# A change to a kernel

A Trainium2 kernel in raw Bass. Each change is traced through the code before it is run; then its result is given, and at the end why.

## The inputs

From the reference program:

~~~python
kernel_name = 'mk_decoder_preln_d1_seqx_r8_9f9217'
~~~

The reference program's inputs, by name, type and shape:

~~~text
x: float32 [128, 64, 128]
ctx_1024: float32 [128, 64, 128]
mask_Bx1xSxS2_bf0: bool [128, 1, 64, 64]
L0_attn_qkv_w: float32 [384, 128]
L0_attn_qkv_b: float32 [384]
L0_attn_out_w: float32 [128, 128]
L0_attn_out_b: float32 [128]
L0_xattn_wq_w: float32 [128, 128]
L0_xattn_wq_b: float32 [128]
L0_xattn_wk_w: float32 [128, 128]
L0_xattn_wk_b: float32 [128]
L0_xattn_wv_w: float32 [128, 128]
L0_xattn_wv_b: float32 [128]
L0_xattn_wo_w: float32 [128, 128]
L0_xattn_wo_b: float32 [128]
L0_xattn_ln_g: float32 [128]
L0_xattn_ln_b: float32 [128]
L0_ffn_centroids: float32 [8, 128]
L0_ffn_ln_g: float32 [8, 128]
L0_ffn_ln_b: float32 [8, 128]
L0_ffn_w1: float32 [8, 512, 128]
L0_ffn_b1: float32 [8, 512]
L0_ffn_w2: float32 [8, 128, 512]
L0_ffn_b2: float32 [8, 128]
~~~

## The kernel

This version passes the check below. Parts that the changes do not touch are left out, as marked.

~~~python
from contextlib import ExitStack
import numpy as np
import concourse.bass as bass
from concourse import mybir
FP32 = mybir.dt.float32
F32R = mybir.dt.float32r
BF16 = mybir.dt.bfloat16
I32 = mybir.dt.int32
U32 = mybir.dt.uint32
ALU = mybir.AluOpType
ACT = mybir.ActivationFunctionType
AX = mybir.AxisListType
P = 128
D = 128
H, HD = 16, 8
SQ = 64
J = 2
TG = J * P
E, F = 8, 512
FC = F // P
EPS = 1e-5
NEG = -1.0e30
RB = 12
ROW = 136
C_M, C_V, C_RS, C_A, C_R, C_C, C_AL, C_ID = range(D, D + 8)
class Steps:
    def __init__(self, sem, names, total):
        self.sem, self.names, self.next, self.total = sem, names.split(), 0, total
    def at(self, n, name):
        if isinstance(n, int):
            n = min(n, self.total - 1)
        return n * len(self.names) + (self.names.index(name) + 1)
    def done(self, name):
        assert self.names[self.next] == name, (self.names[self.next], name)
        self.next = (self.next + 1) % len(self.names)
        return self.sem, 1
class Stage:
    def __init__(self, name, pieces, total, sem):
        self.piece = {}
        for p in pieces.split("|"):
            steps = Steps(sem(f"{name}_{p.split()[0]}"), p, total)
            self.piece.update({step: steps for step in p.split()})
    def done(self, name):
        return self.piece[name].done(name)
class Group:
    def __init__(self, c, it=None):
        self.c, self.it = c, it
        self.n = c if it is None else it * 2 + c
        self.half = c // 2 if it is None else it + c // 2
        self.par = c % 2
    def back(self, k):
        return Group(self.c - k, self.it)
    def within(self, total):
        return self.it is not None or 0 <= self.c < total
class Block:
    def __init__(self, c, it=None, step=0):
        self.c, self.it, self.step = c, it, step
        self.n = c if it is None else it * step + c
        self.half = c // 2 if it is None else it * (step // 2) + c // 2
        self.quarter = c // 4 if it is None else it * (step // 4) + c // 4
        self.turn = c // RB if it is None or step < RB else it * (step // RB) + c // RB
    def within(self, total):
        return self.it is not None or 0 <= self.c < total
    def on(self, k):
        return Block(self.c + k, self.it, self.step)
class Waits:
    passed = None
def wait_for(eng, sem, v, alone=False):
    if not isinstance(v, int):
        eng.wait_ge(sem, v)
        if alone or eng.engine in (mybir.EngineType.Pool, mybir.EngineType.SP):
            eng.sem_inc(Waits.passed, 1)
    elif v > 0:
        eng.wait_ge(sem, v)
def wait(eng, steps, n, name, alone=False):
    if isinstance(steps, Stage):
        steps = steps.piece[name]
    wait_for(eng, steps.sem, steps.at(n, name), alone)
def wait_dma(eng, sems, g, count=1):
    wait_for(eng, sems[g.par], (g.half + 1) * (16 * count))
def decoder_kernel(nc, x, ctx, mask, wself, wcross, bcol, brow, cent, w1t, lngb, b1c, w2t, b2r,
                   consts, negq, negk, padc, out):
    NB = x.shape[0]
    T = NB * SQ
    NT = T // P
    NG = NT // J
    CAP = T + P
    NBLK = NT + E - 1
# ... lines 89 to 95 left out
    rows = nc.dram_tensor("expert_rows", [E * CAP + P, ROW], FP32, kind="Internal").ap()
    es = ExitStack()
    with es:
        def sb(name, shape, dt=FP32):
            return es.enter_context(nc.sbuf_tensor(name, shape, dt))
        def two(name, shape, dt=FP32):
            return [sb(f"{name}_{i}", shape, dt) for i in range(2)]
        def sem(name):
            return es.enter_context(nc.semaphore(name))
        ws = sb("ws", [P, 6, D])
        WQP, WKP, WV, WO = (ws[:, i, :] for i in (1, 3, 4, 5))
        wcx = sb("wcx", [P, 4 * D + E])
        wc = wcx[:, 0:4 * D].rearrange("p (i d) -> p i d", i=4)
        WOX = wcx[:, 3 * D:4 * D + E]
# ... lines 110 to 232 left out
        used_0 = sb("used_0", [P, 1])
        cum = sb("cum", [P, E])
        geb = sb("geb", [P, NBLK, E])
        gnb = sb("gnb", [P, NBLK, E])
        bex = sb("bex", [P, NBLK])
        bst = sb("bst", [P, NBLK])
        bti = sb("bti", [P, 2, NBLK], I32)
        pri = sb("pri", [P, E], I32)
        padt = sb("padt", [P, ROW])
        rb = [sb(f"rb{i}", [P, ROW]) for i in range(RB)]
        tok_i = sb("tok_i", [P, NT], I32)
        xh = two("xh", [P, D])
        bs = [sb(f"bs{i}", [P, D]) for i in range(RB)]
        xhT = two("xhT", [P, P])
        w1b = two("w1b", [P, F])
        hT = two("hT", [P, FC, P])
        yb = two("yb", [P, D])
        yo = [sb(f"yo{i}", [P, D]) for i in range(4)]
        quad = es.enter_context(nc.psum_tensor("quad", [P, 4, 512], FP32))
        side = es.enter_context(nc.psum_tensor("side", [P, 4, 512], FP32))
        bank = [quad[:, i, :] for i in range(4)] + [side[:, i, :] for i in range(4)]
        M = bank[0:2]
        YB = bank[4:6]
        HT = [bank[2:4], bank[6:8]]
        def XT(b):
            return bank[0] if b.c < SHARED else bank[b.c % 2]
        def stage_steps(name, pieces):
            return Stage(name, pieces, NG, sem)
        pe_f = stage_steps("pe_front", "xT | QK | V")
        pe_s = stage_steps("pe_scores_for_max", "s0 s1 s2 s3 | m")
        pe_a = stage_steps("pe_attention", "s0 s1 s2 s3 | p0 | p1")
        pe_t = stage_steps("pe_cross", "cT | out | KV | xT | gram | Q2 | A | o2")
        pe_r = stage_steps("pe_route", "rank")
        ac_l = stage_steps("act_norm_x", "n")
        ac_f = stage_steps("act_front", "xT | V0 V1 | hi")
        ac_a = stage_steps("act_exp", "e0 | e1")
        ac_t = stage_steps("act_cross", "cT | kv | n | xT | Q2 | A | s0 s1")
        ac_r = stage_steps("act_route", "id | ea al1 | neg | ab")
        ac_v = stage_steps("act_variances", "eL | eT nT | eU | eR eR2")
        dv_l = stage_steps("dve_norm_x", "b0 b1 a0 a1")
        dv_f = stage_steps("dve_front", "q1 q2 k1 k2 | sh")
        dv_s = stage_steps("dve_maxima", "m0 | m1")
        ac_s = stage_steps("act_maxima", "x")
        dv_a = stage_steps("dve_attention", "ot | rd | tr")
        dv_t = stage_steps("dve_cross", "x1 | b0 b1 a0 a1 | mt | y1")
        dv_r = stage_steps("dve_route", "w0 w1 | b0 b1 a0 a1 | af | g | i0 i1 | f | o | al | tot | pr | sl | si")
        po_l = stage_steps("pool_norm_x", "pow")
        po_f = stage_steps("pool_front", "qk | lo")
        po_a = stage_steps("pool_attention", "n0 n1")
        po_t = stage_steps("pool_cross", "pow mr | x1b | std pow2 | zg")
        po_r = stage_steps("pool_route", "pow | R mr | z")
        d_x = [sem(f"dma_x{i}") for i in range(2)]
        d_xr = [sem(f"dma_x_again{i}") for i in range(2)]
        d_c = [sem(f"dma_ctx{i}") for i in range(2)]
        d_by = [sem(f"dma_by_head{i}") for i in range(2)]
        d_s = [sem(f"dma_scatter{i}") for i in range(2)]
        d_ident = sem("dma_identity")
        d_wself = sem("dma_self_weights")
        d_rope = sem("dma_rotation")
        d_const = sem("dma_constants")
        d_bias = sem("dma_biases_and_cross_weights")
        d_late = sem("dma_late_constants")
        d_mask = sem("dma_mask")
        d_weights = sem("dma_ffn_weights")
        d_pad = sem("dma_pad_rows")
        s_vec = sem("setup_vector")
        s_pe = sem("setup_tensor")
        s_centre = sem("setup_centred_weights")
        s_tab = sem("block_table")
        s_part = sem("setup_output_bias")
        s_kv = sem("setup_key_value_bias")
        s_mean = sem("setup_row_means")
        s_gain = sem("setup_routing_weights")
        s_turn = sem("setup_turned_weights")
        s_clear = sem("setup_cleared_heads")
        s_masks = sem("setup_scalar_masks")
        s_pads = sem("pad_rows_known")
        s_padt = sem("pad_row_numbers")
        s_zero = sem("setup_vector_zeros")
        s_pool = sem("setup_pool")
        s_mask = sem("setup_mask")
        s_chain = sem("block_table_chain")
        s_early = sem("early_block_table_chain")
        d_rb = [sem(f"dma_rows{i}") for i in range(RB)]
        d_o = [sem(f"dma_out{i}") for i in range(4)]
        ffn = {k: Steps(sem(f"ffn_{k}"), k, NBLK) for k in
               ("pe_xT", "pe_h", "pe_y", "act_xT", "act_w1", "act_relu", "dve_xh", "dve_relu",
                "dve_yb", "dve_yo", "act_base")}
        Waits.passed = sem("waits_passed")
        def wait_b(eng, kind, n):
            wait(eng, ffn[kind], n, kind)
        def wait_rows(eng, b):
            wait_for(eng, d_rb[b.c % RB], (b.turn + 1) * 16)
        def wait_out(eng, b):
            wait_for(eng, d_o[b.c % 4], b.quarter * 16)
        block = es.enter_context(nc.Block())
        DEPTH = 8
        FIRST, TOTAL = DEPTH + 2, NG + DEPTH
        SHARED = 28
        def stage(g, back, op, *args):
            if g.back(back).within(NG):
                op(g.back(back), *args)
        def rounds(one, count, early=None):
            for i in range(count):
                one(Group(i))
                if early:
                    early(i)
        BANK = {
            "max_scores0": bank[0],
            "max_scores1": bank[1],
            "max_scores2": bank[2],
            "max_scores3": bank[3],
            "ctx_turned": bank[4],
            "x_turned": bank[5],
            "values": bank[7],
            "x1_turned": bank[6],
            "cross_keys_values": bank[4],
            "ranks": bank[6],
            "queries_keys": bank[5],
            "cross_queries": bank[7],
            "max_rows": bank[6],
            "scores0": bank[0],
            "scores1": bank[1],
            "scores2": bank[2],
            "scores3": bank[3],
            "projected": bank[4],
            "attended": bank[7],
            "values_keys0": bank[5],
            "values_keys1": bank[6],
            "cross_output": bank[4],
            "weighted": bank[7],
        }
        MOVED = {"ranks": NG - 3, "projected": NG - 1, "attended": NG - 2, "x1_turned": NG - 2,
                 "cross_queries": NG - 2, "cross_output": NG - 2}
        def at(use, g):
            return bank[1] if use in MOVED and g.n >= MOVED[use] else BANK[use]
        N_CONST, N_BIAS, N_LATE, N_WEIGHTS, N_ROPE = 3, 10, 4, 2 * E, 10
        LOAD_AT, WEIGHTS_AT = 4, 10
        KV_READY, OUT_READY, KV_WHOLE, OUT_WHOLE = 8, 9, 3, 4
        CT = 2
        SETUP = bank[4]
        EARLY_AT = (NG - 5, NG - 2, NG - 1, NG, NG + 1, NG + 2)
        def first(eng, g, sem_, count):
            if g.n == 0:
                eng.wait_ge(sem_, count)
        @block.sync
        def _(sp):
            i1 = 4 * SQ + D + P
            def late_loads(i):
                if i == 0:
                    for dst, src in ((cf[:, i1:cf.shape[1]], consts[:, i1:cf.shape[1]]), (nqf[:, :], negq),
                                     (nkf[:, :], negk)):
                        sp.dma_start(dst, src).then_inc(d_const, 16)
                if i == 1:
                    for dst, src in ((br[:, :, :].rearrange("p a d -> p (a d)"), brow.partition_broadcast(P)),
                                     (wc, wcross), (cT, cent),
                                     *[(ln_c[:, r:r + 1], brow[(r + 1) * D:(r + 2) * D].rearrange("(d o) -> d o", o=1))
                                       for r in range(3)]):
                        sp.dma_start(dst, src).then_inc(d_bias, 16)
                    for q in range(4):
                        sp.dma_start(wop[32 * q:32 * q + 32, :],
                                     wself.rearrange("(r i d) a n -> i a r d n", r=4, i=4)[q, 5, :, :, :]
                                     ).then_inc(d_bias, 16)
                k = i - LOAD_AT
                if k == 0:
                    sp.dma_start(mk[:, :, :], m_rows).then_inc(d_mask, 16)
                    for dst, src in ((gb[:, :, :], lngb), (b1[:, :, :], b1c), (padt[:, :], padc)):
                        sp.dma_start(dst, src).then_inc(d_late, 16)
                    sp.dma_start(b2[:, :, :].rearrange("p e d -> p (e d)"),
                                 b2r.partition_broadcast(P)).then_inc(d_late, 16)
                k = i - WEIGHTS_AT
                if 0 <= k < 2 * E:
                    part = slice(k // 2, k // 2 + 1)
                    if k % 2 == 0:
                        sp.dma_start(w1[:, part, :], w1t[:, part, :]).then_inc(d_weights, 16)
                    else:
                        sp.dma_start(w2[:, part, :, :], w2t[:, part, :, :]).then_inc(d_weights, 16)
            def load_x(g):
                wait(sp, ac_l, g.n - 2, "n")
                sp.dma_start(xin[g.par][:, :, :],
                             x_rows[bass.ds(g.n * TG, TG), :].rearrange("(j p) d -> p j d", j=J)
                             ).then_inc(d_x[g.par], 16)
            def load_again(g):
                wait(sp, dv_t, g.n - 2, "x1")
                sp.dma_start(xr[g.par][:, :, :],
                             x_rows[bass.ds(g.n * TG, TG), :].rearrange("(j p) d -> p j d", j=J)
                             ).then_inc(d_xr[g.par], 16)
            def load_ctx(g):
                wait(sp, pe_t, g.n - 2, "cT")
                sp.dma_start(cin[g.par][:, :, :],
                             c_rows[bass.ds(g.n * TG, TG), :].rearrange("(j p) d -> p j d", j=J)
                             ).then_inc(d_c[g.par], 16)
            def by_head(g):
                first(sp, g, s_clear, 2)
                wait(sp, pe_s, g.n - 2, "s3")
                wait(sp, pe_a, g.n - 2, "s3")
                wait(sp, po_f, g.n, "qk")
                for i in range(4):
                    sp.dma_start(ex[g.par][i:P:4, i, :, :], qk[g.par][i:P:4, :, :]).then_inc(d_by[g.par], 16)
            def one(g):
                stage(g, 4, load_again)
                stage(g, 0, load_x)
                stage(g, 1, by_head)
                stage(g, 0, load_ctx)
            rounds(one, NG + 4, early=late_loads)
            sp.wait_ge(s_padt, 1)
            sp.dma_start(rows[E * CAP:E * CAP + P, :], padt[:, :]).then_inc(d_pad, 16)
            def fetch(b):
                if b.c >= RB:
                    wait_out(sp, b.on(4 - RB))
                wait_b(sp, "dve_yo", b.n - RB)
                at = nc.sync.value_load(bti[0:1, 1, bass.ds(b.n, 1)], min_val=0, max_val=E * CAP)
                sp.dma_start(rb[b.c % RB][:, :], rows[bass.ds(at, P), :]).then_inc(d_rb[b.c % RB], 16)
            sp.wait_ge(s_tab, 1)
            sp.wait_ge(d_s[0], 16 * J * ((GT + 1) // 2))
            sp.wait_ge(d_s[1], 16 * J * (GT // 2))
            for c in range(NB1 - 4):
                fetch(Block(c))
            sp.wait_ge(s_pads, 1)
            for e in range(E):
                at = nc.sync.value_load(pri[0:1, e:e + 1], min_val=0, max_val=(e + 1) * CAP - P)
                sp.dma_start(rows[bass.ds(at, P), :], padt[:, :]).then_inc(d_pad, 16)
            for c in range(NB1 - 4, NB1):
                fetch(Block(c))
            sp.wait_ge(d_pad, 16 * (E + 1))
            sp.wait_ge(s_tab, 2)
            sp.wait_ge(d_s[0], 16 * J * ((NG + 1) // 2))
            sp.wait_ge(d_s[1], 16 * J * (NG // 2))
            for c in range(NB1, NBLK):
                fetch(Block(c))
            for i in range(4):
                sp.wait_ge(d_o[i], 16 * ((NBLK - i + 3) // 4))
        @block.tensor
        def _(pe):
            mm, tr = nc.tensor.matmul, nc.tensor.transpose
            pe.wait_ge(d_wself, 16)
            pe.wait_ge(s_pool, 1)
            mm(M[0][:, 0:3 * D].rearrange("p (a d) -> p a d", d=D), mean_m[:, :], ws[:, 0:5:2, :], start=True, stop=True
               ).then_inc(s_pe, 1)
            pe.wait_ge(d_ident, 16)
            BEFORE = {
                "max_scores0": [(ac_a, "e0", -1), (dv_s, "m0", -1)],
                "max_scores1": [(ac_a, "e0", -1), (dv_s, "m0", -1)],
                "max_scores2": [(ac_a, "e1", -1), (dv_s, "m1", -1)],
                "max_scores3": [(ac_a, "e1", -1), (dv_s, "m1", -1)],
                "ctx_turned": [(dv_t, "y1", -3), (dv_t, "x1", -2), (ac_t, "kv", -1), (ac_t, "cT", -1)],
                "x_turned": [(dv_t, "mt", -3), (dv_f, "k2", -1), (ac_f, "xT", -1)],
                "values": [(dv_a, "ot", -2), (ac_t, "A", -4), (ac_t, "Q2", -4), (ac_f, "V1", -1)],
                "x1_turned": [(dv_t, "mt", 1), (ac_s, "x", 1), (dv_r, "tot", -3), (ac_t, "xT", -1)],
                "cross_keys_values": [(ac_t, "cT", 0), (dv_t, "y1", -3), (dv_t, "x1", -2), (ac_t, "kv", -1)],
                "ranks": [(ac_t, "xT", 2), (dv_t, "mt", 3), (ac_s, "x", 3), (dv_r, "tot", -1)],
                "queries_keys": [(ac_f, "xT", 0), (dv_t, "mt", -3), (dv_f, "k2", -1)],
                "cross_queries": [(ac_f, "V1", 3), (dv_a, "ot", 1), (ac_t, "A", -1), (ac_t, "Q2", -1)],
                "max_rows": [(dv_r, "tot", -4), (ac_t, "xT", -2), (dv_t, "mt", -1), (ac_s, "x", -1)],
                "scores0": [(dv_s, "m0", 0), (ac_a, "e0", -1)],
                "scores1": [(dv_s, "m0", 0), (ac_a, "e0", -1)],
                "scores2": [(dv_s, "m1", 0), (ac_a, "e1", -1)],
                "scores3": [(dv_s, "m1", 0), (ac_a, "e1", -1)],
                "projected": [(ac_t, "kv", 1), (ac_t, "cT", 1), (dv_t, "y1", -2), (dv_t, "x1", -1)],
                "attended": [(ac_t, "Q2", 0), (ac_f, "V1", 3), (dv_a, "ot", 1), (ac_t, "A", -1)],
                "values_keys0": [(dv_f, "k2", 2), (ac_f, "xT", 2), (dv_t, "mt", -1)],
                "values_keys1": [(ac_s, "x", 0), (dv_r, "tot", -4), (ac_t, "xT", -2), (dv_t, "mt", -1)],
                "cross_output": [(dv_t, "x1", 1), (ac_t, "kv", 2), (ac_t, "cT", 2), (dv_t, "y1", -1)],
                "weighted": [(ac_t, "A", -2), (ac_t, "Q2", -2), (ac_f, "V1", 1), (dv_a, "ot", -1)],
            }
            DRAIN = {
                ("x1_turned", -2): (ac_a, "e0", -1),
                ("cross_queries", -2): (ac_t, "xT", -2),
                ("attended", -2): (ac_t, "Q2", -2),
                ("cross_output", -2): (ac_t, "A", -2),
                ("projected", -1): (dv_t, "y1", -2),
                ("ranks", -3): (dv_t, "x1", -1),
                ("x1_turned", -1): (dv_r, "tot", -3),
                ("cross_queries", -1): (ac_t, "xT", -1),
                ("attended", -1): (ac_t, "Q2", -1),
                ("cross_output", -1): (ac_t, "A", -1),
                ("ranks", -2): (dv_t, "y1", -1),
                ("ranks", -1): (dv_r, "tot", -2),
            }
            setup = {"bank": None}
            def free(g, use):
                if (use, g.n - NG) in DRAIN:
                    stage, name, n = DRAIN[use, g.n - NG]
                    wait(pe, stage, NG + n, name)
                    return
                if setup["bank"] is not None and BANK[use] is setup["bank"]:
                    pe.wait_ge(s_part, 1)
                    setup["bank"] = None
                for stage, name, ahead in BEFORE[use] if g.n < FIRST or g.n >= NG - FIRST else BEFORE[use][:1]:
                    wait(pe, stage, g.n + ahead, name)
            def constants():
                pe.wait_ge(d_bias, 16 * N_BIAS)
                pe.wait_ge(s_masks, 1)
                to = SETUP
                mm(to[:, 0:D], bvx[:, :], WO, start=True, stop=True)
                mm(to[:, D:2 * D], mean_m[:, :], wc[:, 0, :], start=True, stop=True)
                mm(to[:, 2 * D:2 * D + E], mean_m[:, :], cT, start=True, stop=True).then_inc(s_pe, 1)
                setup["bank"] = to
            def x_turned(g):
                wait(pe, ac_l, g.n, "n")
                free(g, "x_turned")
                for j in range(J):
                    last = tr(BANK["x_turned"][:, j * P:(j + 1) * P], xn[g.par][:, j, :], identf)
                last.then_inc(*pe_f.done("xT"))
            def queries_keys(g):
                first(pe, g, s_centre, 1)
                wait(pe, ac_f, g.n, "xT")
                free(g, "queries_keys")
                for i, w in enumerate((WQP, WKP)):
                    last = mm(BANK["queries_keys"][:, i * TG:(i + 1) * TG], w, xT[g.par][:, :], start=True, stop=True)
                last.then_inc(*pe_f.done("QK"))
                if g.n == 1:
                    constants()
            def values(g):
                first(pe, g, s_centre, 1)
                wait(pe, ac_f, g.n, "xT")
                free(g, "values")
                for j in range(J):
                    last = mm(BANK["values"][:, j * D:(j + 1) * D], xT[g.par][:, j * P:(j + 1) * P], WV,
                              start=True, stop=True)
                last.then_inc(*pe_f.done("V"))
            def max_scores(g):
                first(pe, g, s_zero, 4)
                first(pe, g, s_masks, 1)
                for r_ in range(4):
                    free(g, f"max_scores{r_}")
                for h_ in range(2):
                    for r_ in range(4):
                        strip = slice(32 * r_, 32 * r_ + 32)
                        mm(quad[:, r_, :].rearrange("p (x k) -> p x k", k=SQ)[:, :, 32 * h_:32 * h_ + 32],
                           row_q[strip, h_, :, :].rearrange("p b q -> p (b q)"),
                           late_k[strip, :].unsqueeze(1).broadcast_to((32, 4 * J, 32)),
                           start=h_ == 0, stop=False, tile_position=(32 * r_, 0))
                wait_dma(pe, d_by, g, 4)
                for j in range(J):
                    for b in range(2):
                        own = slice((2 * j + b) * SQ, (2 * j + b + 1) * SQ)
                        for r_ in range(4):
                            strip = slice(32 * r_, 32 * r_ + 32)
                            last = mm(quad[64 * b:64 * b + 64, r_, 256 * j:256 * j + 256],
                                      qk[g.par][strip, 0, own], ex[g.par][strip, :, 1, own],
                                      start=False, stop=j == J - 1, tile_position=(32 * r_, 64 * b))
                            if j == J - 1 and b == 1:
                                last.then_inc(*pe_s.done(f"s{r_}"))
            def max_rows(g):
                first(pe, g, s_zero, 4)
                wait(pe, ac_f, g.n, "hi")
                wait(pe, po_f, g.n, "lo")
                free(g, "max_rows")
                for j in range(J):
                    for b in range(2):
                        last = mm(BANK["max_rows"][:, j * SQ:(j + 1) * SQ],
                                  mt[g.par][:, b, j, :, :].rearrange("p r c -> p (r c)"),
                                  ident_b[:, 64 * b:64 * b + 64], start=j == 0 and b == 0, stop=j == J - 1 and b == 1)
                last.then_inc(*pe_s.done("m"))
            def scores(g):
                first(pe, g, s_vec, 1)
                first(pe, g, s_masks, 1)
                for r_ in range(4):
                    free(g, f"scores{r_}")
                wait_dma(pe, d_by, g, 4)
                for j in range(J):
                    for b in range(2):
                        own = slice((2 * j + b) * SQ, (2 * j + b + 1) * SQ)
                        for r_ in range(4):
                            strip = slice(32 * r_, 32 * r_ + 32)
                            mm(quad[64 * b:64 * b + 64, r_, 256 * j:256 * j + 256],
                               qk[g.par][strip, 1, own], ex[g.par][strip, :, 0, own],
                               start=j == 0, stop=False, tile_position=(32 * r_, 64 * b))
                for h_ in range(2):
                    for r_ in range(4):
                        strip = slice(32 * r_, 32 * r_ + 32)
                        mm(quad[:, r_, :].rearrange("p (x q) -> p x q", q=SQ)[:, :, 32 * h_:32 * h_ + 32],
                           row_kk[strip, h_, :, :].rearrange("p b k -> p (b k)"),
                           early_q[strip, :].unsqueeze(1).broadcast_to((32, 4 * J, 32)),
                           start=False, stop=False, tile_position=(32 * r_, 0))
                wait(pe, ac_s, g.n, "x")
                for i in range(4):
                    for r_ in range(4):
                        strip = slice(32 * r_, 32 * r_ + 32)
                        last = mm(quad[:, r_, :].rearrange("p (j i q) -> p j i q", j=J, i=4)[:, :, i, :],
                                  pick[strip, i, :, :].rearrange("p b k -> p (b k)"),
                                  shift[g.par][strip, :].rearrange("p (j q) -> p j q", j=J),
                                  start=False, stop=i == 3, tile_position=(32 * r_, 0))
                        if i == 3:
                            last.then_inc(*pe_a.done(f"s{r_}"))
            def weighted(g, h_):
                wait(pe, ac_a, g.n, f"e{h_}")
                if h_ == 0:
                    wait(pe, ac_f, g.n, "V1")
                    free(g, "weighted")
                to = BANK["weighted"].rearrange("p (j a r q) -> p j a r q", j=J, a=2, r=4)
                for r_ in (2 * h_, 2 * h_ + 1):
                    for j in range(J):
                        for i in range(4):
                            last = mm(to[32 * i:32 * i + 32, j, :, r_, :], vau[g.par][:, j, 4 * r_ + i, :],
                                      prob[g.par][:, r_, (4 * j + i) * SQ:(4 * j + i + 1) * SQ],
                                      start=True, stop=True, tile_position=(0, 32 * i))
                last.then_inc(*pe_a.done(f"p{h_}"))
            def ctx_turned(g):
                wait_dma(pe, d_c, g)
                free(g, "ctx_turned")
                if g.n == CT:
                    pe.wait_ge(s_gain, 3)
# ... lines 637 to 658 left out
            def x1_turned(g):
                wait(pe, ac_t, g.n, "n")
                free(g, "x1_turned")
                if g.n == 0:
                    wait(pe, ac_t, CT, "cT")
                    mm(at("x1_turned", g)[:, TG:TG + E], woT[:, :], gc[:, 0:E], start=True, stop=True)
                for j in range(J):
                    last = tr(at("x1_turned", g)[:, j * P:(j + 1) * P], xn1[g.par][:, j, 0:D], identf)
                last.then_inc(*pe_t.done("xT"))
# ... lines 668 to 683 left out
            def cross_queries(g):
                first(pe, g, s_part, 1)
                wait(pe, ac_t, g.n, "xT")
                free(g, "cross_queries")
                mm(at("cross_queries", g)[:, 0:TG], wc[:, 0, :], xT1[g.par][:, :], start=True, stop=True
                   ).then_inc(*pe_t.done("Q2"))
# ... lines 690 to 714 left out
            def cross_output(g):
                free(g, "cross_output")
                W = D + 3 * E
# ... lines 718 to 744 left out
            def one(g):
                stage(g, 4, max_scores)
                stage(g, 4, ctx_turned)
                stage(g, 2, x_turned)
                stage(g, 3, values)
                stage(g, 6, x1_turned)
                stage(g, 4, cross_keys_values)
                stage(g, 8, ranks)
                stage(g, 2, queries_keys)
                stage(g, 6, cross_queries)
                stage(g, 4, max_rows)
                stage(g, 4, scores)
                stage(g, 5, projected)
                stage(g, 6, attended)
                stage(g, 4, values_keys)
                stage(g, 6, cross_output)
                stage(g, 4, weighted, 0)
                stage(g, 4, weighted, 1)
            def expert(b):
                if b.c == NB1:
                    pe.wait_ge(s_tab, 2)
                return nc.tensor.value_load(bti[0:1, 0, bass.ds(b.n, 1)], min_val=0, max_val=E - 1)
            def transposed(b):
                if b.c == 0:
                    wait(pe, ac_a, NG - 1, "e0")
                if 0 < b.c <= SHARED:
                    wait_b(pe, "act_xT", b.n - 1)
                if b.c == SHARED + 1:
                    wait(pe, dv_r, NG - 1, "tot")
                wait_b(pe, "dve_xh", b.n)
                tr(XT(b)[:, 0:P], xh[b.c % 2][:, :], identf).then_inc(*ffn["pe_xT"].done("pe_xT"))
# ... lines 776 to 862 left out
            def norm_x(g):
                wait(ac, pe_f, g.n - 2, "xT")
                wait(ac, po_l, g.n, "pow")
                for j in range(J):
                    last = act(xn[g.par][:, j, :], xin[g.par][:, j, :], ACT.Copy, scale=rs["L"][g.par][:, j:j + 1])
                last.then_inc(*ac_l.done("n"))
            def x_turned(g):
                wait(ac, pe_f, g.n - 2, "QK")
                wait(ac, pe_f, g.n - 2, "V")
                wait(ac, pe_f, g.n, "xT")
                cp(xT[g.par][:, :], BANK["x_turned"][:, 0:TG]).then_inc(*ac_f.done("xT"))
                if g.n == 1:
                    masks()
            def values(g):
                first(ac, g, s_pool, 2)
                wait(ac, pe_a, g.n - 2, "p1")
                wait(ac, pe_f, g.n, "V")
                for b in range(2):
                    cp(vau[g.par][64 * b:64 * b + 64, :, :, 16 * b:16 * b + HD],
                       BANK["values"][64 * b:64 * b + 64, 0:TG].rearrange("p (j h d) -> p j h d", j=J, h=H)
                       ).then_inc(*ac_f.done(f"V{b}"))
            def max_by_head(g):
                wait(ac, pe_a, g.n - 2, "s3")
                wait(ac, pe_s, g.n, "m")
                cp(shift[g.par][:, :], BANK["max_rows"][:, 0:J * SQ]).then_inc(*ac_s.done("x"))
# ... lines 888 to 897 left out
            def exp(g, h_):
                wait(ac, pe_a, g.n - 2, f"p{h_}")
                wait(ac, pe_a, g.n, f"s{2 * h_ + 1}")
                act(prob[g.par][:, 2 * h_:2 * h_ + 2, :], quad[:, 2 * h_:2 * h_ + 2, :], ACT.Exp
                    ).then_inc(*ac_a.done(f"e{h_}"))
            def ctx_turned(g):
                wait(ac, pe_t, g.n - 2, "KV")
                wait(ac, pe_t, g.n, "cT")
                if g.n == CT:
                    cp(woT[:, :], BANK["ctx_turned"][:, TG:TG + P])
                    act(kr, BANK["ctx_turned"][:, TG + P:TG + P + 3 * E], ACT.Copy, scale=float(D)
                        ).then_inc(s_turn, 1)
                cp(cxT[g.par][:, :], BANK["ctx_turned"][:, 0:TG]).then_inc(*ac_t.done("cT"))
            def cross_keys_values(g):
                wait(ac, pe_t, g.n - 2, "gram")
                wait(ac, pe_t, g.n, "KV")
                cp(kv2[g.par][:, :, :, :].rearrange("p j a d -> p (j a d)"), BANK["cross_keys_values"][:, :]
                   ).then_inc(*ac_t.done("kv"))
            def norm_x1(g):
                wait(ac, pe_t, g.n - 2, "xT")
                wait(ac, dv_t, g.n - 2, "y1")
                wait(ac, po_t, g.n, "mr")
                for j in range(J):
                    last = act(xn1[g.par][:, j, 0:D], x1[g.par][:, j, :], ACT.Identity, scale=rs["T"][g.par][:, j:j + 1],
                               bias=mr[g.par][:, j:j + 1])
                last.then_inc(*ac_t.done("n"))
            def x1_turned(g):
                wait(ac, pe_t, g.n - 2, "o2")
                wait(ac, pe_t, g.n, "xT")
                if g.n == 0:
                    cp(wcx[:, 4 * D:4 * D + E], at("x1_turned", g)[:, TG:TG + E])
                cp(xT1[g.par][:, :], at("x1_turned", g)[:, 0:TG]).then_inc(*ac_t.done("xT"))
            def cross_queries(g):
                wait(ac, pe_t, g.n - 2, "A")
                wait(ac, pe_t, g.n, "Q2")
                act(q2[g.par][:, :], at("cross_queries", g)[:, 0:TG], ACT.Identity, bias=bc[:, 4:5]
                    ).then_inc(*ac_t.done("Q2"))
            def attended(g):
                wait(ac, pe_t, g.n - 2, "o2")
                wait(ac, pe_t, g.n, "A")
                cp(av[g.par][:, :], at("attended", g)[:, 0:TG]).then_inc(*ac_t.done("A"))
            def squares(g):
                wait(ac, dv_t, g.n, "y1")
                for j in range(J):
                    act(ysq[j][:, :], y1[g.par][:, j, 0:D], ACT.Square, accum_out=ss[g.par][:, j:j + 1]
                        ).then_inc(*ac_t.done(f"s{j}"))
                wait(ac, po_t, g.n - 2, "pow2")
                wait(ac, ac_t, g.n, "s1")
                act(ve["U"][g.par][:, :], ss[g.par][:, :], ACT.Copy, scale=1.0 / D, bias=EPS
                    ).then_inc(*ac_v.done("eU"))
            def var_x(g):
                wait(ac, po_l, g.n - 2, "pow")
                wait(ac, dv_l, g.n, "a1")
                act(ve["L"][g.par][:, :], mv["L"][g.par][:, :, 1], ACT.Copy, bias=EPS).then_inc(*ac_v.done("eL"))
            def var_x1(g):
                wait(ac, po_t, g.n - 2, "std")
                wait(ac, po_t, g.n - 2, "mr")
                wait(ac, dv_t, g.n, "a1")
                act(ve["T"][g.par][:, :], mv["T"][g.par][:, :, 1], ACT.Copy, bias=EPS).then_inc(*ac_v.done("eT"))
                act(ng[g.par][:, :], mv["T"][g.par][:, :, 0], ACT.Copy, scale=-1.0).then_inc(*ac_v.done("nT"))
            def var_x2(g):
                wait(ac, po_r, g.n - 2, "pow")
                wait(ac, dv_r, g.n, "a1")
                act(ve2[g.par][:, :, 0], pay[g.par][:, :, C_V], ACT.Copy, bias=EPS).then_inc(*ac_v.done("eR"))
                act(ve2[g.par][:, :, 1], pay[g.par][:, :, C_V], ACT.Copy, scale=1.0 + EPS, bias=EPS * EPS
                    ).then_inc(*ac_v.done("eR2"))
# ... lines 964 to 972 left out
            def token_ids(g):
                first(ac, g, s_pool, 2)
                first(ac, g, s_vec, 1)
                wait_dma(ac, d_s, g.back(2), J)
                cp(pay[g.par][:, :, C_ID].bitcast(I32), tok_i[:, g.n * J:(g.n + 1) * J]).then_inc(*ac_r.done("id"))
            def exp_affinity(g):
                wait(ac, dv_r, g.n - 2, "al")
                wait(ac, po_r, g.n, "z")
                act(ea[g.par][:, :], zn[g.par][:, :], ACT.Exp, scale=-1.0).then_inc(*ac_r.done("ea"))
                wait(ac, ac_r, g.n, "ea")
                act(ea1[g.par][:, :], ea[g.par][:, :], ACT.Copy, bias=1.0).then_inc(*ac_r.done("al1"))
                wait(ac, po_r, g.n, "mr")
                act(pay[g.par][:, :, C_C], pay[g.par][:, :, C_C], ACT.Copy, scale=-1.0).then_inc(*ac_r.done("neg"))
            def turned(b, e):
                wait_b(ac, "pe_xT", b.n)
                act(xhT[b.c % 2][:, :], XT(b)[:, 0:P], ACT.Identity, scale=gb[:, 0, bass.ds(e, 1)],
                    bias=gb[:, 1, bass.ds(e, 1)]).then_inc(*ffn["act_xT"].done("act_xT"))
            def relu(b, e):
                u = b.c % 2
                wait_b(ac, "pe_h", b.n)
                for c in range(2):
                    last = act(hT[u][:, c, :], HT[u][0][:, c * P:(c + 1) * P], ACT.Relu,
                               bias=b1[:, bass.ds(e, 1), c])
                last.then_inc(*ffn["act_relu"].done("act_relu"))
            def expert(b):
                if b.c == NB1:
                    ac.wait_ge(s_tab, 2)
                return nc.scalar.value_load(bti[0:1, 0, bass.ds(b.n, 1)], min_val=0, max_val=E - 1)
            def stage_w1(b, e):
                u = b.c % 2
                cp(w1b[u][:, :], w1[:, bass.ds(e, 1), :].rearrange("p e f -> p (e f)")
                   ).then_inc(*ffn["act_w1"].done("act_w1"))
            def base(b):
                q = b.c % RB
                wait_rows(ac, b)
                wait_b(ac, "dve_yo", b.n - RB)
                act(bs[q][:, :], rb[q][:, 0:D], ACT.Identity, scale=rb[q][:, C_R:C_R + 1],
                    bias=rb[q][:, C_C:C_C + 1]).then_inc(*ffn["act_base"].done("act_base"))
            def first_two(b):
                ac.wait_ge(d_late, 16 * N_LATE)
                ac.wait_ge(d_weights, 16 * N_WEIGHTS)
                ac.wait_ge(s_tab, 1)
                e0, e1 = expert(b), expert(b.on(1))
                stage_w1(b, e0)
                stage_w1(b.on(1), e1)
                return e0, e1
            def one(g):
                stage(g, 5, var_x1)
                stage(g, 1, norm_x)
                stage(g, 6, squares)
                stage(g, 5, norm_x1)
                stage(g, 3, ctx_turned)
                stage(g, 1, x_turned)
                stage(g, 7, exp_affinity)
                stage(g, 5, x1_turned)
                stage(g, 2, values)
                stage(g, 3, max_high)
                stage(g, 6, scaled_scores)
                stage(g, 6, token_ids)
                stage(g, 5, cross_queries)
                stage(g, 3, max_by_head)
                stage(g, 6, var_x2)
                stage(g, 3, cross_keys_values)
                stage(g, 3, exp, 0)
                stage(g, 0, var_x)
                stage(g, 5, attended)
                stage(g, 3, exp, 1)
# ... lines 1040 to 1053 left out
            def step(b, e0, last):
                e2 = expert(b.on(2)) if b.c + 2 < last else None
                relu(b, e0)
                base(b)
                if e2 is not None:
                    stage_w1(b.on(2), e2)
                    turned(b.on(2), e2)
                return e2
# ... lines 1062 to 1109 left out
            def stats(stage, g, src, dst, key, b, a):
                for j in range(J):
                    v.bn_stats(stat[key][g.par][:, j, :], src(j)).then_inc(*stage.done(f"{b}{j}"))
                for j in range(J):
                    wait(dv, stage, g.n, f"{b}{j}")
                    v.bn_aggr(dst(j), stat[key][g.par][:, j, :]).then_inc(*stage.done(f"{a}{j}"))
# ... lines 1116 to 1164 left out
            def key_value_bias(second):
                in_parts(br[:, 4:6, :].rearrange("p a d -> p (a d)"), bkv[:, :], 0, s_kv, second)
# ... lines 1167 to 1187 left out
            def output_bias(second):
                dv.wait_ge(s_part, 1)
                dv.wait_ge(s_turn, 1)
                in_parts(orow[:, :], bo[:, :], 1, s_part, second)
            def bias_parts(i):
                if i in (5, 6):
                    key_value_bias(i == 6)
                if i in (7, 8):
                    output_bias(i == 8)
# ... lines 1197 to 1220 left out
            def partners(g):
                wait(dv, po_f, g.n - 2, "qk")
                wait(dv, dv_f, g.n, "k2")
                v.stream_shuffle(t3[g.par][:, :, :].rearrange("p a t -> p (a t)"),
                                 t2[g.par][:, :, :].rearrange("p a t -> p (a t)"),
                                 [p ^ 16 for p in range(32)]).then_inc(*dv_f.done("sh"))
                if g.n == 1:
                    centred()
# ... lines 1229 to 1237 left out
            def weighted_turned(g):
                wait(dv, po_a, g.n - 2, "n1")
                wait(dv, pe_a, g.n, "p1")
                v.transpose(ot[g.par][:, :, :, :, :].rearrange("p j x b t -> p (j x b t)"),
                            BANK["weighted"]).then_inc(*dv_a.done("ot"))
            def inverse(g):
                wait(dv, po_a, g.n - 2, "n1")
                wait(dv, dv_a, g.n, "ot")
                v.reciprocal(rd[g.par][:, :, :, :], ot[g.par][:, :, :, :, HD]).then_inc(*dv_a.done("rd"))
            def turned_back(g):
                wait(dv, pe_t, g.n - 2, "out")
                wait(dv, po_a, g.n, "n1")
                v.transpose(ont[g.par][:, :, :, :, :].rearrange("p j b a q -> p (j b a q)"),
                            on[g.par][:, :, :, :, :].rearrange("p j b x d -> p (j b x d)")
                            ).then_inc(*dv_a.done("tr"))
            def x1_sum(g):
                wait_dma(dv, d_xr, g)
                wait(dv, dv_r, g.n - 2, "w1")
                wait(dv, dv_t, g.n - 2, "a1")
                wait(dv, pe_t, g.n, "out")
                v.tensor_tensor(x1[g.par][:, :, :].rearrange("p j d -> p (j d)"), at("projected", g)[:, 0:TG],
                                xr[g.par][:, :, :].rearrange("p j d -> p (j d)"), ALU.add
                                ).then_inc(*dv_t.done("x1"))
            def stats_x1(g):
                wait(dv, dv_t, g.n, "x1")
                wait(dv, ac_v, g.n - 2, "nT")
                stats(dv_t, g, lambda j: x1[g.par][:, j, :], lambda j: mv["T"][g.par][:, j, :], "T", "b", "a")
            def own_head(g):
                wait(dv, pe_t, g.n - 2, "A")
                wait(dv, pe_t, g.n, "gram")
                v.tensor_tensor(mt2[g.par][:, :, :, :],
                                side[:, 1:1 + 2, 0:J * SQ].rearrange("p b (j d) -> p b j d", d=SQ),
                                headmask64[:, :].unsqueeze(1).unsqueeze(1).broadcast_to((P, 2, J, SQ)), ALU.mult
                                ).then_inc(*dv_t.done("mt"))
# ... lines 1272 to 1282 left out
            def x2_sum(g):
                wait(dv, po_t, g.n, "x1b")
                wait(dv, po_t, g.n, "zg")
                wait(dv, po_t, g.n, "pow2")
                wait_dma(dv, d_s, g.back(2), J)
                for j in range(J):
                    v.scalar_tensor_tensor(pay[g.par][:, j, 0:D], yg[g.par][:, j, :], sc[g.par][:, j, 0:1],
                                           x1[g.par][:, j, :], ALU.mult, ALU.add).then_inc(*dv_r.done(f"w{j}"))
            def stats_x2(g):
                wait(dv, dv_r, g.n, "w1")
                stats(dv_r, g, lambda j: pay[g.par][:, j, 0:D], lambda j: pay[g.par][:, j, C_M:C_V + 1],
                      "R", "b", "a")
            def affinities(g):
                wait(dv, ac_r, g.n, "ab")
                wait(dv, dv_r, g.n - 2, "i1")
                v.tensor_reduce(af[g.par][:, :, :],
                                y1[g.par][:, :, D:D + 3 * E].rearrange("p j (a e) -> p j e a", e=E), AX.X, ALU.add).then_inc(*dv_r.done("af"))
            def largest(g):
                wait(dv, po_r, g.n - 2, "z")
                wait(dv, dv_r, g.n - 2, "i1")
                wait(dv, dv_r, g.n, "af")
                v.tensor_reduce(best[g.par][:, :], af[g.par][:, :, :], AX.X, ALU.max).then_inc(*dv_r.done("g"))
            def largest_at(g):
                wait(dv, dv_r, g.n - 2, "f")
                wait(dv, dv_r, g.n, "g")
                for j in range(J):
                    v.scalar_tensor_tensor(at8[g.par][:, j, :], af[g.par][:, j, :], best[g.par][:, j:j + 1],
                                           rank8[:, :], ALU.is_equal, ALU.mult).then_inc(*dv_r.done(f"i{j}"))
            def first_of_them(g):
                wait(dv, dv_r, g.n - 2, "o")
                wait(dv, dv_r, g.n, "i1")
                v.tensor_reduce(lead[g.par][:, :], at8[g.par][:, :, :], AX.X, ALU.max).then_inc(*dv_r.done("f"))
            def choose(g):
                wait(dv, dv_r, g.n, "f")
                wait(dv, dv_r, g.n - 2, "pr")
                wait(dv, pe_r, g.n - 2, "rank")
                v.scalar_tensor_tensor(ohb[g.par][:, 0:J, :], lead[g.par][:, :].unsqueeze(2).broadcast_to((P, J, E)),
                                       1.0, rank8[:, :].unsqueeze(1).broadcast_to((P, J, E)), ALU.max,
                                       ALU.is_equal).then_inc(*dv_r.done("o"))
            def rows_in(b):
                q = b.c % RB
                wait_rows(dv, b)
                wait_b(dv, "pe_xT", b.n - 2)
                v.tensor_scalar(xh[b.c % 2][:, :], rb[q][:, 0:D], rb[q][:, C_M:C_M + 1],
                                rb[q][:, C_A:C_A + 1], ALU.subtract, ALU.mult
                                ).then_inc(*ffn["dve_xh"].done("dve_xh"))
            def relu(b, e):
                u = b.c % 2
                wait_b(dv, "pe_h", b.n)
                for c in range(2, FC):
                    last = v.tensor_scalar(hT[u][:, c, :], HT[u][1][:, (c - 2) * P:(c - 1) * P],
                                           b1[:, bass.ds(e, 1), c], 0.0, ALU.add, ALU.max)
                last.then_inc(*ffn["dve_relu"].done("dve_relu"))
            def expert(b):
                if b.c == NB1:
                    dv.wait_ge(s_tab, 2)
                return nc.vector.value_load(bti[0:1, 0, bass.ds(b.n, 1)], min_val=0, max_val=E - 1)
            def alpha(g):
                wait(dv, ac_r, g.n, "al1")
                v.reciprocal(pay[g.par][:, :, C_AL], ea1[g.par][:, :]).then_inc(*dv_r.done("al"))
            def counted(g):
                wait(dv, pe_r, g.n, "rank")
                v.tensor_copy(cnt[:, :], at("ranks", g)[:, J * E:(J + 1) * E]).then_inc(*dv_r.done("tot"))
                if g.n == GT - 1:
                    wait(dv, dv_r, g.n, "tot")
                    dv.wait_ge(s_early, 1)
                    v.scalar_tensor_tensor(te[:, :], cnt[:, :], -float(P - 1), over[:, :], ALU.add, ALU.add
                                           ).then_inc(s_early, 1)
            def own_rank(g):
                wait(dv, dv_r, g.n - 2, "sl")
                wait(dv, pe_r, g.n, "rank")
                v.tensor_tensor(rk[g.par][:, :, :], at("ranks", g)[:, 0:J * E].rearrange("p (j e) -> p j e", e=E),
                                ohb[g.par][:, 0:J, :], ALU.mult).then_inc(*dv_r.done("pr"))
            def slots(g):
                wait(dv, dv_r, g.n, "pr")
                wait(dv, dv_r, g.n - 2, "si")
                v.tensor_reduce(slf[g.par][:, :], rk[g.par][:, :, :], AX.X, ALU.add).then_inc(*dv_r.done("sl"))
                wait(dv, dv_r, g.n, "sl")
                wait_dma(dv, d_s, g.back(2), J)
                v.tensor_scalar(sli[g.par][:, :], slf[g.par][:, :], 0.0, None, ALU.add).then_inc(*dv_r.done("si"))
            def one(g):
                bias_parts(g.c)
                if g.c in EARLY_AT:
                    early_table(EARLY_AT.index(g.c))
                stage(g, 4, weighted_turned)
                stage(g, 7, choose)
                stage(g, 4, inverse)
                stage(g, 3, row_max, 0)
                stage(g, 3, row_max, 1)
                stage(g, 6, x2_sum)
                stage(g, 7, own_rank)
                stage(g, 7, alpha)
                stage(g, 7, counted)
                stage(g, 7, slots)
                stage(g, 4, turned_back)
                stage(g, 6, stats_x2)
                stage(g, 1, rotate)
                stage(g, 6, affinities)
                stage(g, 0, stats_x)
                stage(g, 4, x1_sum)
                stage(g, 4, stats_x1)
                stage(g, 6, largest)
                stage(g, 6, largest_at)
                stage(g, 3, own_head)
                stage(g, 6, first_of_them)
                stage(g, 5, y_sum)
                stage(g, 1, partners)
# ... lines 1390 to 1506 left out
            def chosen(g):
                largest(g)
                largest_at(g)
                first_of_them(g)
                choose(g)
# ... lines 1512 to 1594 left out
            def cleared():
                for k in range(2):
                    v.memset(pay[k][:, :, :], 0.0)
                    last = v.memset(vau[k][:, :, :, :], 0.0)
                last.then_inc(s_pool, 1)
            def std_x(g):
                wait(po, ac_l, g.n - 2, "n")
                wait(po, ac_v, g.n, "eL")
                v.tensor_tensor(rs["L"][g.par][:, :], ve["L"][g.par][:, :], half[:, 0:J], ALU.pow
                                ).then_inc(*po_l.done("pow"))
                if g.n == 1:
                    cleared()
            def rotated(g):
                wait_dma(po, d_by, g.back(2), 4)
                wait(po, pe_s, g.n - 2, "s3")
                wait(po, pe_a, g.n - 2, "s3")
                wait(po, dv_f, g.n, "sh")
                v.tensor_tensor(qk[g.par][:, :, :], t1[g.par][:, :, :], t3[g.par][:, :, :], ALU.subtract
                                ).then_inc(*po_f.done("qk"))
            def max_low(g):
                wait(po, pe_s, g.n - 2, "m")
                wait(po, ac_f, g.n, "hi")
                for b in range(2):
                    last = v.tensor_tensor(mt[g.par][:, b, :, :, 8 * b + 4:8 * b + 8],
                                           mx[g.par][:, :, :].rearrange("p r (j i) -> p j r i", i=4),
                                           mt[g.par][:, b, :, :, 8 * b:8 * b + 4], ALU.add)
                last.then_inc(*po_f.done("lo"))
            def divide(g):
                wait(po, dv_a, g.n - 2, "tr")
                wait(po, dv_a, g.n, "rd")
                for b in range(2):
                    v.tensor_tensor(on[g.par][:, :, b, :, :],
                                    ot[g.par][:, :, :, b, 0:HD],
                                    rd[g.par][:, :, :, b].unsqueeze(3).broadcast_to((P, J, 8, HD)), ALU.mult
                                    ).then_inc(*po_a.done(f"n{b}"))
# ... lines 1630 to 1638 left out
            def offset_x1(g):
                first(po, g, d_bias, 16 * N_BIAS)
                wait(po, dv_t, g.n, "a1")
                wait(po, ac_t, g.n, "n")
                v.tensor_tensor(x1[g.par][:, :, :], x1[g.par][:, :, :],
                                LNB.unsqueeze(1).broadcast_to((P, J, D)), ALU.add).then_inc(*po_t.done("x1b"))
# ... lines 1645 to 1653 left out
            def gain(g):
                wait(po, dv_r, g.n - 2, "w1")
                wait(po, dv_t, g.n, "y1")
                v.tensor_tensor(yg[g.par][:, :, :], y1[g.par][:, :, 0:D], LNG.unsqueeze(1).broadcast_to((P, J, D)),
                                ALU.mult).then_inc(*po_t.done("zg"))
            def std_x2(g):
                wait(po, ac_v, g.n, "eR2")
                v.tensor_tensor(pay[g.par][:, :, C_RS:C_A + 1], ve2[g.par][:, :, :],
                                half[:, :].rearrange("p (j a) -> p j a", a=2), ALU.pow).then_inc(*po_r.done("pow"))
            def row_scalars(g):
                px = pay[g.par]
                if g.n == 0:
                    po.wait_ge(s_mask, 3)
                wait(po, po_r, g.n, "pow")
                v.tensor_tensor(px[:, :, C_R], pen[:, g.n * J:(g.n + 1) * J], px[:, :, C_RS], ALU.add
                                ).then_inc(*po_r.done("R"))
                v.tensor_tensor(px[:, :, C_C], px[:, :, C_M], px[:, :, C_RS], ALU.mult).then_inc(*po_r.done("mr"))
            def scaled_affinity(g):
                wait(po, ac_r, g.n - 2, "ea")
                wait(po, po_r, g.n, "pow")
                wait(po, dv_r, g.n, "g")
                v.tensor_tensor(zn[g.par][:, :], best[g.par][:, :], pay[g.par][:, :, C_RS], ALU.mult
                                ).then_inc(*po_r.done("z"))
# ... lines 1677 to 1685 left out
            def one(g):
                stage(g, 6, std_y)
                stage(g, 4, divide)
                stage(g, 3, max_low)
                stage(g, 7, scatter_rows, 0)
                stage(g, 7, scatter_rows, 1)
                stage(g, 5, offset_x1)
                stage(g, 6, std_x2)
                stage(g, 0, std_x)
                stage(g, 6, row_scalars)
                stage(g, 4, std_x1)
                stage(g, 5, gain)
                stage(g, 6, scaled_affinity)
                stage(g, 1, rotated)
# ... lines 1700 to 1705 left out
            def scatter(b):
                number = rb[b.c % RB][:, C_ID:C_ID + 1].bitcast(I32)
                wait_b(po, "dve_yo", b.n)
                v.indirect_dma_start(
                    out=o_rows, out_offset=bass.IndirectOffsetOnAxis(ap=number, axis=0),
                    in_=yo[b.c % 4][:, :], in_offset=None, bounds_check=T - 1, oob_is_err=False
                ).then_inc(d_o[b.c % 4], 16)
# ... lines 1713 to 1785 left out
def kernel(x, ctx_1024, mask_Bx1xSxS2_bf0, L0_attn_qkv_w, L0_attn_qkv_b, L0_attn_out_w, L0_attn_out_b,
# ... lines 1787 to 1815 left out
    args = [nc.dram_tensor(n, v.shape, mybir.dt.from_np(v.dtype), kind="ExternalInput").ap()
            for n, v in arrays.items()]
    args.append(nc.dram_tensor("out", x.shape, FP32, kind="ExternalOutput").ap())
# ... lines 1819 to 1822 left out
~~~

## The check

Each version is built for the chip and then run in the instruction-level simulator with its race detector on. The run must end, and the outputs must be finite and agree with the reference within bounds. A version can fail by a data race, a semaphore race, a deadlock, NaN or inf, wrong values, a read of memory that it has not written, or a refusal by the build. The simulator fills memory that was never written with NaN and refuses most reads of bytes that still belong to an earlier tile. The race detector takes semaphore waits and drains, with what follows from them, as order. Queue order serves between TensorE's matmuls and transposes, except in the row-tile case below; on another engine it does not order a compute instruction's write after an earlier compute instruction's read, whatever the distance. It also counts as data races, when nothing orders them, two engines on one PSUM bank and 32-partition quadrant, reads included; two matmuls from different row tiles of one tiling mode into one bank and quadrant; and two Pool instructions in which different Q7 cores both read or both write the same 16 partitions, the cores being counted from each operand's start partition. A wait on an engine's compute instruction covers its earlier compute instructions. Most reads of SBUF or PSUM bytes last written under another tensor's name are refused, padding included.

## Change 1, to the kernel above

~~~diff
--- before.py
+++ after.py
@@ -430,10 +430,10 @@
                 for i in range(4):
                     sp.dma_start(ex[g.par][i:P:4, i, :, :], qk[g.par][i:P:4, :, :]).then_inc(d_by[g.par], 16)
             def one(g):
+                stage(g, 0, load_x)
+                stage(g, 2, by_head)
+                stage(g, 2, load_ctx)
                 stage(g, 4, load_again)
-                stage(g, 0, load_x)
-                stage(g, 1, by_head)
-                stage(g, 0, load_ctx)
             rounds(one, NG + 4, early=late_loads)
             sp.wait_ge(s_padt, 1)
             sp.dma_start(rows[E * CAP:E * CAP + P, :], padt[:, :]).then_inc(d_pad, 16)
~~~

### Trace

1. The diff has one hunk, the body of `one(g)` on the sync queue.
- `load_x` moves to the front, lag 0 kept: `xin`, `d_x`, wait on `ac_l` "n".
- `by_head` goes from lag 1 to lag 2: `ex`, `qk`, `d_by`, waits on `s_clear`, `pe_s` "s3", `pe_a` "s3", `po_f` "qk".
- `load_ctx` goes from lag 0 to lag 2: `cin`, `d_c`, wait on `pe_t` "cT".
- `load_again` moves to the end, lag 4 kept: `xr`, `d_xr`, wait on `dv_t` "x1".

2. Coverage. `rounds(one, NG + 4, ...)` runs i = 0..NG+3. At lag 2, group NG-1 is issued at i = NG+1; at lag 4, at i = NG+3. All groups are issued, in rising order, with unchanged waits. Consumers still wait for (half+1)·16·count on the parity semaphore.

3. Rounds by hand. The sync round is i.
- i=0: load_x(0); the wait value at(-2,"n") = -1 is skipped.
- i=1: load_x(1).
- i=2: load_x(2) waits n(0), then by_head(0), load_ctx(0).
- i=4: load_x(4), by_head(2), load_ctx(2), load_again(0).
- i=NG+3: load_again(NG-1) only.

4. A common clock for the deadlock question. PE round r does x_turned(r-2) and scores(r-4). ACT round a does norm_x(a-1) and x_turned(a-1). Setting ACT, DVE and Pool rounds to time r-1, group g is at PE time g+2 in x_turned and at ACT round g+1, time g+2. Then stats_x(g) (DVE round g) is at time g+1, so x(g) is needed by then. rotated(g) (Pool round g+1) ends time g+2. max_scores(g) and ctx_turned(g) start time g+4.

5. Does sync round i wait only on events that need no later sync work?
- load_x(i): n(i-2), ACT round i-1, early in time i.
- by_head(i-2): qk(i-2), end of time i; `pe_a` s3(i-4), time i.
- load_ctx(i-2): cT(i-4), early in time i.
- load_again(i-4): x1(i-6), DVE round i-2, time i-1.

The consumers are stats_x(i) at time i+1, max_scores(i-2) and ctx_turned(i-2) at time i+2, and x1_sum(i-4) at DVE round i, time i+1. Round i therefore waits on time i and supplies time i+1 or later.

6. Is the clock honest, or does a time-i event need time i+1 work? The latest one is qk(i-2) in Pool round i-1. It needs DVE `partners(i-2)` in round i-1, behind x1_sum(i-5), whose `d_xr` load comes from sync round i-1, and stats_x(i-1), fed in sync round i-1. x1_sum(i-5) needs projected(i-5), PE round i, behind max_scores(i-4) and ctx_turned(i-4), both loaded in sync round i-2. PE round i also needs n(i-2) and ACT xT(i-2), from ACT round i-1. Every dependency on the sync queue lands in an earlier round, so no cycle forms.

7. The late loads. `late_loads(i)` follows `one(i)`. The i=0 (`d_const`) and i=1 (`d_bias`) loads now stand ahead of by_head(0); formerly by_head(0) at i=1 preceded the `d_bias` loads. The mask and `d_late` loads at i=4 follow by_head(2) instead of by_head(3), and the weights at i=10..25 move likewise. Relative to the compute waits each is issued earlier or in the same place, which cannot add a cycle. `d_bias`, `d_late` and `d_weights` are waited at full counts in the printed lines. Some waits on `d_const`, `d_mask` and `s_clear` lie in parts left out; the increments per semaphore are unchanged.

8. Was an order lost that came only from a neighbour's wait?
- `xin[par]`: read by `norm_x(g-2)` on ACT, covered by "n", and by stats_x(g-2) on DVE. The chain a1 → eL → pow → n covers the DVE read. `d_x` waiters: stats_x (left out), by the same chain before the next increment.
- `cin[par]`: `wait(sp, pe_t, g.n - 2, "cT")` covers PE's read and its `wait_dma(pe, d_c, g)`. The load is now later than before.
- `xr[par]`: `wait(sp, dv_t, g.n - 2, "x1")` covers the read and the `d_xr` wait in x1_sum(g-2). Moving it to the end only adds waits ahead of it.
- `ex`/`qk`/`d_by`: the PE readers are covered by both "s3" waits. Pool's `wait_dma(po, d_by, g.back(2), 4)` precedes qk(g), which by_head(g) waits for, so the increments for g follow every wait for g-2.

9. load_x(i) is the one DMA that moves earlier, and it loses only the wait x1(i-6) that `load_again` put before it and the later by_head group of the previous round. Neither concerns `xin`. The Trainium skill, "DMA: Bandwidth & Descriptors", warns that two DMAs in flight on one semaphore can meet a wait early. Here load_x(i) is issued after n(i-2), which follows the completed load of i-2, so one load per parity is in flight.

10. The late loads write constant buffers. Earlier issue could race only with a prior use of those buffers; none is printed, and the declarations are partly left out.

11. Weighing. No cycle, no lost order, no changed count was found. The riskiest access is the earlier write of `xin` by load_x, closed by `wait(sp, ac_l, g.n - 2, "n")`. The forecast is a pass.

Verdict before the run: it passes the check (chance of passing: 91 in 100).

### Result

The version passed the check. It also gave the right result on a Trainium2 chip.

## Why change 1 passed

A near version deadlocked:

~~~text
DeadlockException: Deadlock detected!
simulate(): machine quiescent with 55 timeline(s) still parked — deadlock:
  core 0 I-11996: parked on SemWait { wait: SyncWait { sync_type: semaphore, id: 108, ant_name: Some("pe_cross_cT"), wait_mode: sem_ge_imm, wait_value: Some(1), wait_reg: None }, receive_overhead_ns: 8 }
  core 0 I-17682: parked on SemWait { wait: SyncWait { sync_type: semaphore, id: 103, ant_name: Some("pe_scores_for_max_s0"), wait_mode: sem_ge_imm, wait_value: Some(2), wait_reg: None }, receive_overhead_ns: 7 }
[cut]
~~~

From that version to this one:

~~~diff
--- before.py
+++ after.py
@@ -432,7 +432,7 @@
             def one(g):
                 stage(g, 0, load_x)
-                stage(g, 0, load_ctx)
+                stage(g, 2, by_head)
+                stage(g, 2, load_ctx)
                 stage(g, 4, load_again)
-                stage(g, 2, by_head)
             rounds(one, NG + 4, early=late_loads)
             sp.wait_ge(s_padt, 1)
~~~

The change could most easily have broken through a cycle between the sync queue and TensorE. The rule comes from the code: each `wait` blocks the queue it stands on. TensorE's `one` runs `stage(g, 4, max_scores)` before `stage(g, 4, ctx_turned)`, and `max_scores` holds `wait_dma(pe, d_by, g, 4)`. So "cT" of group g needs `by_head(g)` to be issued already.

In the near version, sync round 2 issues `load_ctx(2)` ahead of `by_head(0)`. Its `wait(sp, pe_t, g.n - 2, "cT")` asks for 0·1+1 = 1. I-11996 is parked on `pe_cross_cT` for value 1. ScalarE's `ctx_turned(0)` asks for the same value with `wait(ac, pe_t, g.n, "cT")`, and the cut message does not say which of the two waits I-11996 is; both need the "cT" of group 0. TensorE stands in `max_scores(0)` waiting for `d_by[0]` ≥ 64, which only `by_head(0)` raises. I-17682 waits on `pe_scores_for_max_s0` for 2, which is "s1" of group 0. It is likely the left-out `row_max`, stalled downstream.

Here `stage(g, 2, load_ctx)` makes round i wait for cT(i-4), whose `by_head(i-4)` went out in round i-2. The first real wait comes in round 4, for value 1. The original kernel kept `load_ctx` at lag 0 and was protected by `stage(g, 1, by_head)`, which issued group 0 in round 1.

On the data side, every load keeps its own `g.n - 2` wait, for example `wait(sp, ac_l, g.n - 2, "n")` for `xin`. The near version on a chip: not run.

The trace in hindsight. Steps 5 and 6 decided it: cT(i-4) rests on loads from sync round i-2.

Step 8, "only adds waits ahead of it", is false: `load_again(i-4)` formerly followed `load_ctx(i-1)` and its wait cT(i-3), and now follows cT(i-4).

Step 9, "loses only the wait x1(i-6)" and the `by_head` group, is false: `load_x(i)` also drops from cT(i-3) to cT(i-5). "The one DMA that moves earlier" is false too: the late loads also lose waits, as step 7 says. None of these lost waits guards `xr` or `xin`.

Steps 7, 8 (`stats_x`) and 10 rested on left-out lines; the pass settles them for the check.

To carry over. When the lags or the order of loads on one DMA-issuing queue change, take each load's wait, find the step that raises it, and check that every load needed earlier on that producer's queue has already been issued. Run the first round in which each `g.n - 2` wait becomes positive.
